# A change to a kernel

A Trainium2 kernel in raw Bass. Each change is traced through the code before it is run; then its result is given, and at the end why.

## The inputs

From the reference program:

~~~python
kernel_name = 'mk_adaln_d1_jaxref_r8_1d2f2d'
~~~

The reference program's inputs, by name, type and shape:

~~~text
L0_attn_tokens: float32 [32, 256, 128]
L0_attn_norm_w: float32 [128]
L0_attn_Wq: float32 [128, 1024]
L0_attn_Wkv: float32 [128, 2048]
L0_attn_Wout: float32 [1024, 128]
L0_attn_Wg: float32 [128, 16]
L0_ffn_Wg: float32 [128, 512]
L0_ffn_bg: float32 [512]
L0_ffn_Wu: float32 [128, 512]
L0_ffn_bu: float32 [512]
L0_ffn_Wd: float32 [512, 128]
L0_ffn_bd: float32 [128]
L0_ffn_Wq: float32 [128, 512]
L0_ffn_keys: float32 [4, 64, 2, 64]
L0_ffn_down_embed: float32 [512, 128]
L0_ffn_up_embed: float32 [512, 128]
L0_c: float32 [32, 128]
L0_wmod: float32 [128, 768]
~~~

## The kernel

This version passes the check below. Parts that the changes do not touch are left out, as marked.

~~~python
import concourse.bass as bass
from concourse import mybir
from contextlib import ExitStack
F32 = mybir.dt.float32
F32R = mybir.dt.float32r
ALU = mybir.AluOpType
ACT = mybir.ActivationFunctionType
AX_X = mybir.AxisListType.X
B, N, D = 32, 256, 128
P = 128
TB = N // P
H, DH = 16, 64
NP = H // 2
DI = H * DH
BLOCKS = TB * (TB + 1) // 2
SW = BLOCKS * P
F = 512
FC = F // P
NE = 512
EC = NE // P
RH, NK, KD, TK = 4, 64, 64, 8
NX = NE // NK
NCAND = 20
SCALE = float(DH) ** -0.5
GV = 2 * DI
VCUT = (0, 4, 10, H)
NV = len(VCUT) - 1
LN_EPS = 1e-5
RMS_EPS = 2.0 ** -23
MASKED = -1e30
LARGEST = 3e38
NW = 4
BANK = 512
NMOD = 7
SHARED = (1, 3, 5, 7)
SA, CA, GA, GD, GB, COL = range(NMOD - 1)
def program(nc, x, norm_w, Wq, Wkv, Wout, Wgate, fWg, fbg, fWu, fbu, fWd, fbd, fWq, keys,
            down, up, cond, wmod, out):
    ctx = ExitStack()
    with ctx:
        def sb(name, shape, dt=F32):
            return ctx.enter_context(nc.sbuf_tensor(name, shape, dt))
        def sem(name):
            return ctx.enter_context(nc.semaphore(name))
# ... lines 45 to 47 left out
        nw = sb("nw", [P, 1])
        nwq = sb("nwq", [P, 1])
        cT0 = sb("cT0", [P, P])
# ... lines 51 to 56 left out
        def parts(name, shape):
            return sb(name + "_high", shape, F32R), sb(name + "_low", shape, F32R)
        s_qkv = parts("s_qkv", [P, 3 * DI + H])
# ... lines 60 to 63 left out
        fwqT = sb("fwqT", [P, RH * D])
        key_sb = sb("key_sb", [NK, RH, 2 * KD])
        keyT = sb("keyT", [P, RH * NK])
        down_sb = sb("down_sb", [P, EC, D])
# ... lines 68 to 70 left out
        cT = sb("cT", [P, B])
        wmod_sb = sb("wmod_sb", [P, 6 * D])
        mod_sb = sb("mod_sb", [B, 6 * D])
# ... lines 74 to 77 left out
        mods_dram = nc.dram_tensor("mods_dram", [B, NMOD * D], F32, kind="Internal").ap()
        x_in = sb("x_in", [P, TB, D])
        x_res = sb("x_res", [P, TB, D])
        modA = sb("modA", [P, 2, D])
# ... lines 82 to 88 left out
        h1 = sb("h1", [P, TB, D])
# ... lines 90 to 132 left out
        w_qkv = spare1[:, 0:3 * DI + H]
        spare2 = fexp[:, :, :, :].rearrange("p k h e -> p (k h e)")
        w_g, w_u, w_down, w_sim = (spare2[:, n * F:(n + 1) * F] for n in range(4))
        pS = ctx.enter_context(nc.psum_tensor("pS", [P, 2, 2, BANK], F32))
        pW = [ctx.enter_context(nc.psum_tensor(f"pW{n}", [P, BANK], F32)) for n in range(NW)]
        load_c, load_wmod, load_bd, load_nw = sem("load_c"), sem("load_wmod"), sem("load_bd"), sem("load_nw")
        load_q, load_k, load_gv, load_keys = sem("load_q"), sem("load_k"), sem("load_gv"), sem("load_keys")
        load_down, load_w = sem("load_down"), sem("load_w")
        nwq_ready, qkv_high, qkv_low = sem("nwq_ready"), sem("qkv_high"), sem("qkv_low")
        const_pool, const_dve = sem("const_pool"), sem("const_dve")
        su_pe, su_act, su_dve = sem("su_pe"), sem("su_act"), sem("su_dve")
        mods_stored = sem("mods_stored")
        pick_ready = [sem(f"pick{k}_ready") for k in range(TB)]
        diag_ready = [sem(f"diag{k}_ready") for k in range(TB)]
# ... lines 147 to 152 left out
        def ev(name, n):
            s = sem(name)
            per[name] = (s, n)
            return name
        def at(name, batch, k):
            return batch * per[name][1] + k
        def S(name):
            return per[name][0]
# ... lines 161 to 164 left out
        ln1_chain, attn_chain = ev("ln1_chain", LN1_LINKS), ev("attn_chain", ATTN_LINKS)
# ... lines 166 to 203 left out
        A, Z = B - 2, B - 1
# ... lines 205 to 211 left out
        class Work:
            def __init__(self, eng, i):
                self.eng, self.i = eng, i
            def live(self, off):
                return not isinstance(self.i, int) or 0 <= self.i + off < B
            def has(self, name, k=0):
                return self.live(off_of[name, k])
            def key(self, name, k):
                return bank_of[name, k], off_of[name, k]
            def batch(self, name, k=0):
                return self.i + off_of[name, k]
            def drained(self, name, k, b):
                return drained.get((name, k, b)) if isinstance(b, int) else None
            def bank(self, name, k=0):
                job = self.drained(name, k, self.batch(name, k))
                return pW[job[0] if job else bank_of[name, k]]
# ... lines 228 to 256 left out
            def filled(self, ins, name, k=0):
                job = self.drained(name, k, self.batch(name, k))
                ins.then_inc(drain_full[job[0]] if job else S(work_full[self.key(name, k)]), 1)
            def wait_full(self, name, k=0, b=None):
                b = self.batch(name, k) if b is None else b
                job = self.drained(name, k, b)
# ... lines 263 to 267 left out
            def release(self, ins, name, k=0):
                job = self.drained(name, k, self.batch(name, k))
                ins.then_inc(drain_free[job[0]] if job else S(work_free[self.key(name, k)]), 1)
            def wait_released(self, name, k=0, b=None):
                b = self.batch(name, k) if b is None else b
                job = self.drained(name, k, b)
                if job:
                    self.eng.wait_ge(drain_free[job[0]], job[1])
                    return
                e = work_free[self.key(name, k)]
                self.eng.wait_ge(S(e), at(e, b, place[name, k] + 1))
        def cols_of(k):
            return slice(k * P, (2 * k + 1) * P)
        def den(p):
            return pS[:, p % 2, :, SW:SW + TB]
        def diag(b, k):
            return qk[:, 2 * (b - A) + k, :].rearrange("p (h t) -> p h t", h=RH)
        def turned(b, k):
            return pS[:, b - A, k, :]
        def run(eng, body, first=3, tail=1):
            for i in range(-1, first):
                body(i)
            with eng.Fori(first, B - tail) as i:
                body(i)
            for i in range(B - tail, B + 2):
                body(i)
        block = ctx.enter_context(nc.Block())
        @block.sync
        def _(sp):
            sp.dma_start(x_in[:, :, :], x[0:1].rearrange("o (k p) d -> p (o k) d", p=P)).then_inc(S(x_loaded), 16)
            sp.dma_start(nw[:, :], norm_w.rearrange("(d o) -> d o", o=1), allow_slow_non_contiguous=True).then_inc(load_nw, 16)
            for a in range(2):
                sp.dma_start(fwq_sb[:, :, a, :], fWq[:, a * RH * KD:(a + 1) * RH * KD].rearrange("d (h n) -> d h n", h=RH)).then_inc(load_keys, 16)
            sp.dma_start(key_sb[:, :, :], keys.rearrange("h k p n -> k h (p n)")).then_inc(load_keys, 16)
            sp.dma_start(w_qkv[:, 0:DI], Wq).then_inc(load_q, 16)
            sp.dma_start(w_qkv[:, DI:2 * DI], Wkv[:, 0:DI]).then_inc(load_k, 16)
            sp.dma_start(down_sb[:, :, :], down.rearrange("(c p) d -> p c d", p=P)).then_inc(load_down, 16)
            sp.dma_start(w_qkv[:, GV:GV + H], Wgate).then_inc(load_gv, 16)
            sp.dma_start(w_qkv[:, GV + H:], Wkv[:, DI:2 * DI]).then_inc(load_gv, 16)
            sp.dma_start(w_out[:, :, :], Wout.rearrange("(j p) n -> p j n", p=P)).then_inc(load_w, 16)
            sp.dma_start(w_g[:, :], fWg).then_inc(load_w, 16)
            sp.dma_start(w_u[:, :], fWu).then_inc(load_w, 16)
            sp.dma_start(b_g[:, :], fbg.rearrange("(c p) -> p c", p=P), allow_slow_non_contiguous=True).then_inc(load_w, 16)
            sp.dma_start(b_u[:, :], fbu.rearrange("(c p) -> p c", p=P), allow_slow_non_contiguous=True).then_inc(load_w, 16)
            sp.dma_start(w_d[:, :, :], fWd.rearrange("(c p) n -> p c n", p=P)).then_inc(load_w, 16)
            sp.dma_start(w_up[:, :, :], up.rearrange("(c p) n -> p c n", p=P)).then_inc(load_w, 16)
            def load_modA(b):
                sp.dma_start(modA[:, :, :].rearrange("p m d -> p (m d)"),
                             mods_dram[bass.ds(b, 1), SA * D:(CA + 1) * D].broadcast_to([P, 2 * D])).then_inc(S(modA_loaded), 16)
            def body(i):
                w = Work(sp, i)
                if w.live(2):
                    sp.wait_ge(S(xr_ready), at(xr_ready, i + 1, 1))
                    sp.dma_start(x_in[:, :, :], x[bass.ds(i + 2, 1)].rearrange("o (k p) d -> p (o k) d", p=P)).then_inc(S(x_loaded), 16)
                    if isinstance(i, int) and i == -1:
                        sp.wait_ge(su_dve, SU_LINKS)
                        sp.dma_start(mods_dram, mods[:, :, :].rearrange("b m d -> b (m d)")).then_inc(mods_stored, 16)
                        sp.wait_ge(mods_stored, 16)
                    load_modA(i + 2)
                if w.live(0):
                    if w.live(-1):
                        w.wait_released("op")
                    sp.dma_start(x_res[:, :, :], x[bass.ds(i, 1)].rearrange("o (k p) d -> p (o k) d", p=P)).then_inc(S(res_loaded), 16)
                    if w.live(-1):
                        sp.wait_ge(S(h2T_high), at(h2T_high, i - 1, 1))
                    sp.dma_start(col[:, :], mods_dram[bass.ds(i, 1), COL * D:(COL + 2) * D].rearrange("o (d m) -> d (o m)", m=2)).then_inc(S(col_loaded), 16)
                if w.live(-2):
                    w.wait_released("y")
                    sp.dma_start(out[bass.ds(i - 2, 1)].rearrange("o (k p) d -> p (o k) d", p=P), yo[:, :, :]).then_inc(S(out_stored), 16)
                if w.live(-1):
                    sp.dma_start(modC[:, :, :].rearrange("p m d -> p (m d)"),
                                 mods_dram[bass.ds(i - 1, 1), GB * D:(GB + 1) * D].broadcast_to([P, D])).then_inc(S(modC_loaded), 16)
                if w.live(0):
                    if w.live(-1):
                        sp.wait_ge(S(x2g_ready), at(x2g_ready, i - 1, 1))
                    sp.dma_start(modB[:, :, :].rearrange("p m d -> p (m d)"),
                                 mods_dram[bass.ds(i, 1), GA * D:(GD + 1) * D].broadcast_to([P, 2 * D])).then_inc(S(modB_loaded), 16)
            run(sp, body, tail=2)
            sp.wait_ge(S(out_stored), at(out_stored, B, 0))
        @block.gpsimd
        def _(pool):
# ... lines 349 to 356 left out
            def apart():
                pool.nop(nofuse=True)
# ... lines 359 to 369 left out
            def body(i):
# ... lines 371 to 385 left out
                def products(k):
                    if w.live(-2):
                        for h in range(RH):
                            ins = nc.gpsimd.tensor_tensor(
                                fsum[:, k, h], ex[:, k, h, 0:NX].unsqueeze(2).broadcast_to([P, NX, NK]),
                                ex[:, k, RH + h, :].unsqueeze(1).broadcast_to([P, NX, NK]), ALU.mult)
                        ins.then_inc(S(f_ready[k]), 1)
                def weigh(k):
                    if w.live(-2):
                        pool.wait_ge(S(masks_ready), at(masks_ready, g, k + 1))
                        for h in range(RH):
                            ins = nc.gpsimd.tensor_tensor(fexp[:, k, h, :], fexp[:, k, h, :], fsum[:, k, h].rearrange("p i j -> p (i j)"), ALU.mult)
                        ins.then_inc(S(pool_sum[k]), 1)
# ... lines 399 to 415 left out
                def rstd1():
                    if w.live(1):
                        pool.wait_ge(S(rstd1_in), at(rstd1_in, i + 1, 1))
                        apart()
                        nc.gpsimd.tensor_scalar(ve1[:, :], mv1[:, :, 1], LN_EPS, None, ALU.add).then_inc(S(pool_chain1), 1)
                        pool.wait_ge(S(pool_chain1), at(pool_chain1, i + 1, 1))
                        nc.gpsimd.tensor_tensor(rs1[:, :], ve1[:, :], expo[:, :], ALU.pow).then_inc(S(rstd1_out), 1)
                def rms1():
                    if w.live(1):
                        pool.wait_ge(S(rstd1_in), at(rstd1_in, i + 1, 2))
                        apart()
                        nc.gpsimd.tensor_scalar(me1[:, :], ms1[:, :], 1.0 / D, RMS_EPS, ALU.mult, ALU.add).then_inc(S(pool_chain1), 1)
                        pool.wait_ge(S(pool_chain1), at(pool_chain1, i + 1, 2))
                        nc.gpsimd.tensor_tensor(rr1[:, :], me1[:, :], expo[:, :], ALU.pow).then_inc(S(rstd1_out), 1)
                def rstd2():
                    if w.live(-1):
                        pool.wait_ge(S(rstd2_in), at(rstd2_in, f, 1))
                        apart()
                        nc.gpsimd.tensor_scalar(ve2[:, :], mv2[:, :, 1], LN_EPS, None, ALU.add).then_inc(S(pool_chain2), 1)
                        pool.wait_ge(S(pool_chain2), at(pool_chain2, f, 1))
                        nc.gpsimd.tensor_tensor(rs2[:, :], ve2[:, :], expo[:, :], ALU.pow).then_inc(S(rstd2_out), 1)
                def add_bias():
                    if w.live(-2):
# ... lines 439 to 442 left out
                        nc.gpsimd.tensor_tensor(x2g[:, :, :], x2[:, :, :], modB[:, 1:2, :].broadcast_to([P, TB, D]),
                                                ALU.add).then_inc(S(x2g_ready), 1)
                if isinstance(i, int) and i == 0:
                    pool.wait_ge(su_dve, SU_LINKS)
                    split_weights()
                    rstd1()
# ... lines 449 to 479 left out
        def _(act):
            act.dma_start(c_sb[:, :], cond).then_inc(load_c, 16)
            act.dma_start(wmod_sb[:, :], wmod).then_inc(load_wmod, 16)
            act.dma_start(bd_sb[:, :], fbd.rearrange("(o d) -> o d", o=1).broadcast_to([B, D])).then_inc(load_bd, 16)
            act.wait_ge(load_c, 16)
            nc.scalar.activation(c_th[:, :], c_sb[:, :], ACT.Tanh, scale=0.5).then_inc(su_act, 1)
            def key_weights():
                act.wait_ge(su_pe, 6)
                nc.scalar.copy(w_sim[:, 0:RH * NK], pW[0][:, 0:RH * NK])
                nc.scalar.copy(w_sim[:, RH * NK:2 * RH * NK], pW[1][:, 0:RH * NK]).then_inc(su_act, 1)
            def value_weights():
                act.wait_ge(load_gv, 32)
                nc.scalar.activation(s_qkv[0][:, GV:], w_qkv[:, GV:], ACT.Copy, scale=nw[:, 0:1]).then_inc(qkv_high, 1)
            def down_weights():
                act.wait_ge(su_pe, 7)
                nc.scalar.copy(w_down[:, :], pW[1][:, :]).then_inc(su_act, 1)
            def body(i):
                w = Work(act, i)
                f, g = i - 1, i - 2
                def evacuate(dst, src, name, k=0):
                    w.wait_full(name, k)
                    w.release(nc.scalar.copy(dst, src), name, k)
                def weighted(p):
                    if w.has("PV", p):
                        evacuate(aoT[:, p, :], w.bank("PV", p)[:, 0:N], "PV", p)
                def copy_transposes(p, off):
                    if w.live(off):
                        b = i + off
                        act.wait_ge(S(t_full), at(t_full, b, p + 1))
                        nc.scalar.copy(pT[:, p % 2], pS[:, p % 2, :, 0:SW]).then_inc(S(pT_ready), 1)
                def exp_scores(p):
                    if w.live(0):
                        act.wait_ge(S(max_ready), at(max_ready, i, p + 1))
                        for h in range(2):
                            for k in range(TB):
# ... lines 515 to 517 left out
                def scale_head(p):
                    if w.live(0):
                        act.wait_ge(S(coef_ready), at(coef_ready, i, p + 1))
                        for k in range(TB):
                            ins = nc.scalar.activation(p_sb[:, p % 2, 1, cols_of(k)], pS[:, p % 2, 1, cols_of(k)], ACT.Copy, scale=coef[:, p % 2, 1, k:k + 1])
                        ins.then_inc(S(p1_ready), 1)
                def queries(p):
                    if w.has("QK", p):
                        evacuate(qk[:, p % 4, :], w.bank("QK", p)[:, :], "QK", p)
# ... lines 527 to 539 left out
                def down_tanh(k):
                    if w.has("D", k):
                        w.wait_full("D", k)
                        nc.scalar.activation(d_t[:, k, :], w.bank("D", k)[:, :], ACT.Tanh, scale=0.5).then_inc(S(d_act), 1)
                def gate_up(c):
                    if w.has("GU", c):
                        w.wait_full("GU", c)
                        bank = w.bank("GU", c)
                        nc.scalar.activation(g_t[:, c, :], bank[:, 0:N], ACT.Tanh, bias=b_gh[:, c:c + 1], scale=0.5)
                        nc.scalar.activation(u_sb[:, c, :], bank[:, N:2 * N], ACT.Identity,
                                             bias=b_u[:, c:c + 1]).then_inc(S(gu_act), 1)
                def expert_exp(k):
                    if w.live(-1):
                        w.wait_released("sim", k)
                        if isinstance(i, int) and i == B:
                            act.wait_ge(S(f_ready[k]), at(f_ready[k], g, 1))
                        nc.scalar.activation(ex[:, k].rearrange("p h n -> p (h n)"), sh[:, k].rearrange("p h n -> p (h n)"),
                                             ACT.Exp)
                        if k == TB - 1:
                            act.wait_ge(S(top_d_ready), at(top_d_ready, f, 1))
                            if w.live(-2):
                                act.wait_ge(S(cand_ready), at(cand_ready, g, 1))
                            nc.scalar.activation(tops[:, :, :, :].rearrange("p a h n -> p (a h n)"), top_d[:, :, :, :].rearrange("p a h n -> p (a h n)"),
                                                 ACT.Exp).then_inc(S(tops_ready), 1)
                def total(k):
                    if w.live(-2):
                        act.wait_ge(S(wsum_ready[k]), at(wsum_ready[k], g, 1))
                        nc.scalar.activation(junk[:, :], wsum[:, k, :], ACT.Copy, accum_out=tot[:, k:k + 1]).then_inc(S(tot_ready[k]), 1)
                def rms_scale():
                    if w.live(1):
                        act.wait_ge(S(rstd1_out), at(rstd1_out, i + 1, 2))
                        for k in range(TB):
                            ins = nc.scalar.activation(xr[:, k, :], h1[:, k, :], ACT.Copy, scale=rr1[:, k:k + 1])
                        ins.then_inc(S(xr_ready), 1)
                def experts(k):
                    if w.has("ET", k):
                        evacuate(eT[:, k].rearrange("p c t -> p (c t)"), w.bank("ET", k)[:, :], "ET", k)
                def modulate_h():
                    if w.has("hT"):
                        w.wait_full("hT")
                        act.wait_ge(S(col_loaded), at(col_loaded, f, 16))
                        o = w.bank("hT")[:, 0:N]
                        nc.scalar.activation(o, o, ACT.Identity, bias=col[:, 0:1], scale=col[:, 1:2]).then_inc(S(h2T_mod), 1)
                def high_part(high, parts, name):
                    if w.has(name):
                        if name == "hT":
                            act.wait_ge(S(h2T_mod), at(h2T_mod, f, 1))
                        else:
                            w.wait_full(name)
                        nc.scalar.copy(parts[0][:, :], w.bank(name)[:, 0:N]).then_inc(S(high), 1)
                def diagonals(k):
                    act.wait_ge(S(rz_ready), at(rz_ready, g, 1))
                    for h in range(RH):
                        ins = nc.scalar.activation(diag(g, k)[:, h, :], ident[:, :], ACT.Copy, scale=rz[:, k, h:h + 1])
                    ins.then_inc(diag_ready[k], 1)
                if isinstance(i, int) and i == -1:
                    rms_scale()
                    high_part(xT_high, xT, "xT")
                    value_weights()
                    queries(0)
                    queries(1)
                    return
                if isinstance(i, int) and i == 0:
                    key_weights()
                    exp_scores(0)
                    values(0)
# ... lines 606 to 728 left out
                exp_scores(7)
                gate_up(0)
                queries(0)
                copy_transposes(6, 0)
                scale_head(7)
                queries(1)
            act.wait_ge(su_pe, 3)
            nc.scalar.copy(fwqT[:, :], pS[:, 0, 0, :]).then_inc(su_act, 1)
            act.wait_ge(su_pe, 4)
            nc.scalar.copy(keyT[:, :], pS[:, 0, 1, 0:RH * NK]).then_inc(su_act, 1)
            act.wait_ge(nwq_ready, 1)
            act.wait_ge(load_q, 16)
            nc.scalar.activation(s_qkv[0][:, 0:DI], w_qkv[:, 0:DI], ACT.Copy, scale=nwq[:, 0:1]).then_inc(qkv_high, 1)
            act.wait_ge(load_k, 16)
            nc.scalar.activation(s_qkv[0][:, DI:2 * DI], w_qkv[:, DI:2 * DI], ACT.Copy, scale=nw[:, 0:1]).then_inc(qkv_high, 1)
            run(act, body)
        @block.vector
        def _(dve):
            n_links = {ln1_chain: 0, attn_chain: 0, head_chain: 0, tail_chain: 0}
            def link(ins, chain, b):
                n_links[chain] += 1
                ins.then_inc(S(chain), 1)
                dve.wait_ge(S(chain), at(chain, b, n_links[chain]))
            def apart():
                dve.nop(nofuse=True)
            def done(chain):
                assert n_links[chain] == per[chain][1], (chain, n_links[chain])
                n_links[chain] = 0
            su = [0]
            def su_link(ins):
                su[0] += 1
                ins.then_inc(su_dve, 1)
                dve.wait_ge(su_dve, su[0])
            def stats1(b):
                dve.wait_ge(S(x_loaded), at(x_loaded, b, 16))
                for k in range(TB):
                    ins = nc.vector.bn_stats(st1[:, k, :], x_in[:, k, :])
                link(ins, ln1_chain, b)
                apart()
                for k in range(TB):
                    ins = nc.vector.bn_aggr(mv1[:, k, :], st1[:, k, :])
                ins.then_inc(S(rstd1_in), 1)
            def modulate1(b):
                dve.wait_ge(S(rstd1_out), at(rstd1_out, b, 1))
                if not isinstance(b, int) or b > 0:
                    dve.wait_ge(S(modA_loaded), at(modA_loaded, b - 1, 16))
                for k in range(TB):
                    ins = nc.vector.tensor_scalar(h1[:, k, :], x_in[:, k, :], mv1[:, k, 0:1], rs1[:, k:k + 1], ALU.subtract, ALU.mult)
                link(ins, ln1_chain, b)
                link(nc.vector.tensor_tensor(h1[:, :, :], h1[:, :, :], modA[:, 1:2, :].broadcast_to([P, TB, D]), ALU.mult), ln1_chain, b)
                link(nc.vector.tensor_tensor(h1[:, :, :], h1[:, :, :], modA[:, 0:1, :].broadcast_to([P, TB, D]), ALU.add), ln1_chain, b)
                for k in range(TB):
                    ins = nc.vector.tensor_tensor_reduce(out=sq1[:, k, :], in0=h1[:, k, :], in1=h1[:, k, :], scale=1.0, scalar=0.0,
                                                         op0=ALU.mult, op1=ALU.add, accum_out=ms1[:, k:k + 1])
                ins.then_inc(S(rstd1_in), 1)
                done(ln1_chain)
            dve.wait_ge(load_c, 16)
            dve.wait_ge(su_act, 1)
            su_link(nc.vector.scalar_tensor_tensor(out=c_silu[:, :], in0=c_th[:, :], scalar=1.0, in1=c_sb[:, :], op0=ALU.add, op1=ALU.mult))
            su_link(nc.vector.tensor_scalar(c_silu[:, :], c_silu[:, :], 0.5, None, ALU.mult))
            dve.wait_ge(su_pe, 1)
            nc.vector.tensor_copy(cT[:, :], pW[0][:, 0:B])
            su_link(nc.vector.tensor_copy(cT0[:, :], pW[0][:, 0:1].broadcast_to([P, P])))
            dve.wait_ge(load_nw, 16)
            nc.vector.tensor_scalar(nwq[:, :], nw[:, :], SCALE, None, ALU.mult).then_inc(nwq_ready, 1)
            stats1(0)
            dve.wait_ge(su_pe, 2)
            nc.vector.tensor_copy(modA[:, 0, :], pW[3][:, SA * D:(SA + 1) * D])
            su_link(nc.vector.tensor_scalar(modA[:, 1, :], pW[3][:, CA * D:(CA + 1) * D], 1.0, None, ALU.add))
            modulate1(0)
            def split_qkv(pieces):
                for lo, hi, scale in pieces:
                    ins = nc.vector.scalar_tensor_tensor(out=s_qkv[1][:, lo:hi], in0=w_qkv[:, lo:hi], scalar=scale[:, 0:1], in1=s_qkv[0][:, lo:hi],
                                                         op0=ALU.mult, op1=ALU.subtract)
                ins.then_inc(qkv_low, 1)
            dve.wait_ge(nwq_ready, 1)
            dve.wait_ge(qkv_high, 2)
            split_qkv([(0, 2 * P, nwq), (DI, DI + 2 * P, nw)])
            dve.wait_ge(su_pe, 5)
            nc.vector.tensor_copy(mod_sb[:, 0:BANK], pS[0:B, 1, 0, :])
            su_link(nc.vector.tensor_copy(mod_sb[:, BANK:6 * D], pS[0:B, 1, 1, 0:6 * D - BANK]))
            def split_rest():
                split_qkv([(2 * P, DI, nwq), (DI + 2 * P, 2 * DI, nw)])
                dve.wait_ge(qkv_high, 3)
                split_qkv([(GV, 3 * DI + H, nw)])
            def modulations():
                m6 = mod_sb[:, :].rearrange("b (m d) -> b m d", m=6)
                gates = m6[:, 2:6:3, :]
                nc.vector.tensor_copy(mods[:, SA, :], m6[:, 0, :])
                nc.vector.tensor_scalar(mods[:, CA, :], m6[:, 1, :], 1.0, None, ALU.add)
                pairs = mods[:, COL:COL + 2, :].rearrange("b m d -> b (m d)").rearrange("b (d m) -> b m d", m=2)
                nc.vector.tensor_copy(pairs[:, 0, :], m6[:, 3, :])
                nc.vector.tensor_scalar(pairs[:, 1, :], m6[:, 4, :], 1.0, None, ALU.add)
                nc.vector.tensor_scalar(sgn[:, :, :], gates, 0.0, 2.0, ALU.is_ge, ALU.mult)
                su_link(nc.vector.scalar_tensor_tensor(out=mag[:, :, :], in0=gates, scalar=-1.0, in1=gates, op0=ALU.mult, op1=ALU.max))
                su_link(nc.vector.tensor_scalar(sgn[:, :, :], sgn[:, :, :], -1.0, None, ALU.add))
                su_link(nc.vector.scalar_tensor_tensor(out=mods[:, GA:GB + 1:GB - GA, :], in0=mag[:, :, :], scalar=0.25, in1=sgn[:, :, :],
                                                       op0=ALU.max, op1=ALU.mult))
                dve.wait_ge(load_bd, 16)
                su_link(nc.vector.tensor_tensor(mods[:, GD, :], mods[:, GB, :], bd_sb[:, :], ALU.mult))
            def scale_weights():
                dve.wait_ge(load_w, 112)
                nc.vector.tensor_scalar(w_out[:, :, :], w_out[:, :, :], 0.5, None, ALU.mult)
                nc.vector.tensor_scalar(w_d[:, :, :], w_d[:, :, :], 0.5, None, ALU.mult)
                nc.vector.tensor_scalar(w_up[:, :, :], w_up[:, :, :], 0.5, None, ALU.mult)
                nc.vector.tensor_scalar(b_gh[:, :], b_g[:, :], 0.5, None, ALU.mult).then_inc(const_dve, 1)
            def body(i):
                w = Work(dve, i)
# ... lines 837 to 869 left out
                def gated_down(k):
                    if w.has("D", k):
                        dve.wait_ge(S(d_act), at(d_act, w.batch("D", k), k + 1))
                        ins = nc.vector.scalar_tensor_tensor(out=d_t[:, k, :], in0=d_t[:, k, :], scalar=1.0, in1=w.bank("D", k)[:, :],
                                                             op0=ALU.add, op1=ALU.mult)
                        w.release(ins, "D", k)
                def bias_product(c):
                    if w.has("GU", c):
                        dve.wait_ge(S(gu_act), at(gu_act, w.batch("GU", c), c + 1))
                        nc.vector.scalar_tensor_tensor(out=w.bank("GU", c)[:, 0:N], in0=w.bank("GU", c)[:, 0:N], scalar=b_g[:, c:c + 1],
                                                       in1=u_sb[:, c, :], op0=ALU.add, op1=ALU.mult).then_inc(S(gu_prod), 1)
                def gate_product(c):
                    if w.has("GU", c):
                        dve.wait_ge(S(gu_prod), at(gu_prod, w.batch("GU", c), c + 1))
                        w.release(nc.vector.scalar_tensor_tensor(out=g_t[:, c, :], in0=g_t[:, c, :], scalar=1.0, in1=w.bank("GU", c)[:, 0:N],
                                                                 op0=ALU.add, op1=ALU.mult), "GU", c)
                def low_part(high, parts, name):
                    if w.has(name):
                        dve.wait_ge(S(high), at(high, w.batch(name), 1))
                        w.release(nc.vector.tensor_tensor(parts[1][:, :], w.bank(name)[:, 0:N], parts[0][:, :], ALU.subtract), name)
                def ln1_stats():
                    if w.live(1) and not first:
                        stats1(i + 1)
                def ln1_modulate():
                    if w.live(1) and not first:
                        modulate1(i + 1)
# ... lines 896 to 914 left out
                def ln2_modulate():
                    if w.live(-1):
                        dve.wait_ge(S(rstd2_out), at(rstd2_out, f, 1))
                        for k in range(TB):
                            ins = nc.vector.tensor_scalar(h2[:, k, :], x2[:, k, :], mv2[:, k, 0:1], rs2[:, k:k + 1], ALU.subtract, ALU.mult)
                        ins.then_inc(S(h2_ready), 1)
# ... lines 921 to 968 left out
                def products(k):
                    dve.wait_ge(S(tops_ready), at(tops_ready, g, 1))
                    for h in range(RH):
                        ins = nc.vector.tensor_tensor(fsum[:, k, h], ex[:, k, h, 0:NX].unsqueeze(2).broadcast_to([P, NX, NK]),
                                                      ex[:, k, RH + h, :].unsqueeze(1).broadcast_to([P, NX, NK]), ALU.mult)
                    ins.then_inc(product_link, 1)
                    dve.wait_ge(product_link, 1)
                def pick(k, h):
                    if g == A or k == 1:
                        dve.wait_ge(S(f_ready[k]), at(f_ready[k], g, 1))
                    dve.wait_ge(S(rz_ready), at(rz_ready, g, 1))
                    row = fsum[:, k, h].rearrange("p i j -> p (i j)")
                    nc.vector.scalar_tensor_tensor(out=fexp[:, k, h, :], in0=row, scalar=top8[:, k, h, TK - 1:TK], in1=row,
                                                   op0=ALU.is_ge, op1=ALU.mult, accum_out=left[:, k, h:h + 1]).then_inc(pick_ready[k], 1)
# ... lines 983 to 989 left out
                def mix(k):
                    w.wait_released("ET", k)
                    dve.wait_ge(turned_full[k], g - A + 1)
                    o = eT[:, k].rearrange("p c t -> p (c t)")
                    nc.vector.tensor_tensor(o, o, turned(g, k), ALU.mult).then_inc(mixed_ready[k], 1)
# ... lines 995 to 1115 left out
        @block.tensor
        def _(pe):
            mm, tp = nc.tensor.matmul, nc.tensor.transpose
            pe.wait_ge(const_pool, 2)
            pe.wait_ge(su_dve, 2)
            tp(pW[0][:, 0:B], c_silu[:, :], ident[0:B, 0:B]).then_inc(su_pe, 1)
            pe.wait_ge(su_dve, 3)
            pe.wait_ge(load_wmod, 16)
            mm(pW[3][:, 0:2 * D], cT0[:, :], wmod_sb[:, 0:2 * D], start=True, stop=True).then_inc(su_pe, 1)
            pe.wait_ge(load_keys, 48)
            for h in range(RH):
                ins = tp(pS[:, 0, 0, h * D:(h + 1) * D], fwq_sb[:, h].rearrange("d p n -> d (p n)"), ident[:, :])
            ins.then_inc(su_pe, 1)
            for h in range(RH):
                ins = tp(pS[:, 0, 1, h * NK:(h + 1) * NK], key_sb[:, h, :], ident[0:NK, 0:NK])
            ins.then_inc(su_pe, 1)
            mm(pS[0:B, 1, 0, :], cT[:, :], wmod_sb[:, 0:BANK], start=True, stop=True)
            mm(pS[0:B, 1, 1, 0:6 * D - BANK], cT[:, :], wmod_sb[:, BANK:6 * D], start=True, stop=True).then_inc(su_pe, 1)
            pe.wait_ge(su_act, 3)
            for a in range(2):
                rows = slice(a * KD, (a + 1) * KD)
                for h in range(RH):
                    ins = mm(pW[a][:, h * NK:(h + 1) * NK], fwqT[rows, h * D:(h + 1) * D], keyT[rows, h * NK:(h + 1) * NK],
                             start=True, stop=True)
            ins.then_inc(su_pe, 1)
            pe.wait_ge(su_dve, 4)
            def transpose_down():
                pe.wait_ge(load_down, 16)
                pe.wait_ge(su_act, 4)
                for c in range(EC):
                    ins = tp(pW[1][:, c * P:(c + 1) * P], down_sb[:, c, :], ident[:, :])
                ins.then_inc(su_pe, 1)
            def mm3(o, lhs, rhs):
                mm(o, lhs[0], rhs[0], start=True, stop=False)
                mm(o, lhs[0], rhs[1], start=False, stop=False)
                return mm(o, lhs[1], rhs[0], start=False, stop=True)
            def cols(parts, lo, hi):
                return parts[0][:, lo:hi], parts[1][:, lo:hi]
            def body(i):
                w = Work(pe, i)
                f, g = i - 1, i - 2
                def transpose_rows(name, rows):
                    w.wait_free(name)
                    for k in range(TB):
                        ins = tp(w.bank(name)[:, k * P:(k + 1) * P], rows[:, k, :], ident[:, :])
                    w.filled(ins, name)
                def project_qk(p):
                    if w.has("QK", p):
                        if p == 0:
                            w.wait_released("xT")
                        if isinstance(i, int) and i <= 0:
                            pe.wait_ge(qkv_low, 1 if i < 0 else 2)
                        if isinstance(i, int) and i == 0 and p == 2:
                            pe.wait_ge(su_act, 5)
                        w.wait_free("QK", p)
                        bank = w.bank("QK", p)
                        mm3(bank[:, 0:N], cols(s_qkv, p * P, (p + 1) * P), cols(xT, 0, N))
                        w.filled(mm3(bank[:, N:2 * N], cols(s_qkv, DI + p * P, DI + (p + 1) * P), cols(xT, 0, N)), "QK", p)
                def project_v(n):
                    if w.has("V", n):
                        k, c = divmod(n, NV)
                        lo = GV + (H + VCUT[c] * DH if c else 0)
                        hi = GV + H + VCUT[c + 1] * DH
                        if isinstance(i, int) and i == 0:
                            pe.wait_ge(qkv_low, 3)
                            if n == 0:
                                pe.wait_ge(su_act, 4)
                        w.wait_free("V", n)
                        w.filled(mm3(w.bank("V", n)[:, 0:hi - lo], cols(xT, k * P, (k + 1) * P), cols(s_qkv, lo, hi)), "V", n)
                def scores(p):
                    if w.live(0):
                        w.wait_released("QK", p, i)
                        if p == 1 and isinstance(i, int) and i == 0:
                            pe.wait_ge(su_dve, 5)
                        if p >= 2 or not (isinstance(i, int) and i == 0):
                            pe.wait_ge(S(pT_ready), at(pT_ready, i, p - 1))
                        ps = pS[:, p % 2]
                        for h in range(2):
                            r = slice(h * DH, (h + 1) * DH)
                            mm(ps[:, h, 0:P], qk[r, p % 4, 0:P], qk[r, p % 4, N:N + P], start=True, stop=True, skip_group_check=True)
                        for h in range(2):
                            r = slice(h * DH, (h + 1) * DH)
                            ins = mm(ps[:, h, P:SW], qk[r, p % 4, P:N], qk[r, p % 4, N:2 * N], start=False, stop=True, skip_group_check=True)
                        ins.then_inc(S(s_full), 1)
                def transpose_scores(p, off):
                    if w.live(off):
                        pe.wait_ge(S(p_ready), at(p_ready, i + off, p + 1))
                        if p in SHARED:
                            pe.wait_ge(S(p1_ready), at(p1_ready, i + off, SHARED.index(p) + 1))
                        for h in range(2):
                            for b in range(BLOCKS):
                                ins = tp(pS[:, p % 2, h, b * P:(b + 1) * P], p_sb[:, p % 2, h, b * P:(b + 1) * P], ident[:, :])
                        ins.then_inc(S(t_full), 1)
# ... lines 1209 to 1225 left out
                def transpose_x():
                    if w.has("xT"):
                        pe.wait_ge(S(xr_ready), at(xr_ready, i + 1, 1))
                        transpose_rows("xT", xr)
                def transpose_h():
                    if w.has("hT"):
                        pe.wait_ge(S(h2_ready), at(h2_ready, f, 1))
                        if isinstance(i, int) and i == 1:
                            pe.wait_ge(const_pool, 4)
                        transpose_rows("hT", h2)
# ... lines 1236 to 1246 left out
                def similarity(k):
                    if w.has("sim", k):
                        if k == 0:
                            w.wait_released("hT")
                        w.wait_free("sim", k)
                        w.filled(mm3(w.bank("sim", k)[:, :], cols(h2T, k * P, (k + 1) * P), cols(s_sim, 0, 2 * RH * NK)), "sim", k)
                def project_down(k):
                    if w.has("D", k):
                        w.wait_free("D", k)
                        w.filled(mm3(w.bank("D", k)[:, :], cols(h2T, k * P, (k + 1) * P), cols(s_down, 0, NE)), "D", k)
                def gate_up(c):
                    if w.has("GU", c):
                        w.wait_free("GU", c)
                        bank = w.bank("GU", c)
                        mm3(bank[:, 0:N], cols(s_g, c * P, (c + 1) * P), cols(h2T, 0, N))
                        w.filled(mm3(bank[:, N:2 * N], cols(s_u, c * P, (c + 1) * P), cols(h2T, 0, N)), "GU", c)
# ... lines 1263 to 1284 left out
                def turn_weights(k):
                    seen = (g - A) * (RH + 1)
                    pe.wait_ge(S(pT_ready), at(pT_ready, Z, NP - 1 + g - A))
                    pe.wait_ge(diag_ready[k], g - A + 1)
                    o = turned(g, k)
# ... lines 1290 to 1299 left out
                def project_gated():
                    w.wait_free("y", 0, after=[("GU", c) for c in range(FC)], off=-2)
                    for k in range(TB):
                        o = w.bank("y")[:, k * D:(k + 1) * D]
                        for c in range(FC):
                            mm(o, g_t[:, c, k * P:(k + 1) * P], w_d[:, c, :], start=k + c == 0, stop=False, skip_group_check=True)
                def project_up(k):
                    pe.wait_ge(mixed_ready[k], g - A + 1)
                    o = w.bank("y")[:, k * D:(k + 1) * D]
                    for c in range(EC):
                        ins = mm(o, eT[:, k, c, :], w_up[:, c, :], start=False, stop=c == EC - 1, skip_group_check=True)
                    if k == TB - 1:
                        w.filled(ins, "y")
                if isinstance(i, int) and i == 0:
                    scores(0)
                    scores(1)
                    project_v(0)
                    project_v(3)
                    transpose_down()
                    project_qk(2)
                    project_qk(3)
                    project_v(1)
# ... lines 1322 to 1435 left out
                project_ffn(1)
                gate_up(0)
                project_qk(0)
                transpose_scores(6, 0)
                project_qk(1)
            run(pe, body)
LN1_LINKS, ATTN_LINKS, HEAD_LINKS, TAIL_LINKS, SU_LINKS = 4, NP, 4, 2, 9
_INS = ['L0_attn_tokens', 'L0_attn_norm_w', 'L0_attn_Wq', 'L0_attn_Wkv', 'L0_attn_Wout', 'L0_attn_Wg', 'L0_ffn_Wg',
        'L0_ffn_bg', 'L0_ffn_Wu', 'L0_ffn_bu', 'L0_ffn_Wd', 'L0_ffn_bd', 'L0_ffn_Wq', 'L0_ffn_keys', 'L0_ffn_down_embed',
        'L0_ffn_up_embed', 'L0_c', 'L0_wmod']
def kernel(**inputs):
    import numpy as _np
    import concourse.bacc as _bacc
# ... lines 1449 to 1452 left out
    for name in _INS:
        a = _np.ascontiguousarray(inputs[name])
        arrays[f"in_{name}"] = a
        args.append(nc.dram_tensor(f"in_{name}", a.shape, _mybir.dt.from_np(a.dtype), kind="ExternalInput").ap())
    out = nc.dram_tensor("out", (B, N, D), _mybir.dt.float32, kind="ExternalOutput").ap()
# ... lines 1458 to 1461 left out
~~~

## The check

Each version is built for the chip and then run in the instruction-level simulator with its race detector on. The run must end, and the outputs must be finite and agree with the reference within bounds. A version can fail by a data race, a semaphore race, a deadlock, NaN or inf, wrong values, a read of memory that it has not written, or a refusal by the build. The simulator fills memory that was never written with NaN and refuses most reads of bytes that still belong to an earlier tile.

## Change 1, to the kernel above

~~~diff
--- before.py
+++ after.py
@@ -137,6 +137,7 @@
         pW = [ctx.enter_context(nc.psum_tensor(f"pW{n}", [P, BANK], F32)) for n in range(NW)]
         load_c, load_wmod, load_bd, load_nw = sem("load_c"), sem("load_wmod"), sem("load_bd"), sem("load_nw")
         load_q, load_k, load_gv, load_keys = sem("load_q"), sem("load_k"), sem("load_gv"), sem("load_keys")
+        load_pairs, cond_ready = sem("load_pairs"), sem("cond_ready")
         load_down, load_w = sem("load_down"), sem("load_w")
         nwq_ready, qkv_high, qkv_low = sem("nwq_ready"), sem("qkv_high"), sem("qkv_low")
         const_pool, const_dve = sem("const_pool"), sem("const_dve")
@@ -296,14 +297,16 @@
         def _(sp):
             sp.dma_start(x_in[:, :, :], x[0:1].rearrange("o (k p) d -> p (o k) d", p=P)).then_inc(S(x_loaded), 16)
             sp.dma_start(nw[:, :], norm_w.rearrange("(d o) -> d o", o=1), allow_slow_non_contiguous=True).then_inc(load_nw, 16)
+            sp.dma_start(w_qkv[:, 0:2 * P], Wq[:, 0:2 * P]).then_inc(load_pairs, 16)
+            sp.dma_start(w_qkv[:, DI:DI + 2 * P], Wkv[:, 0:2 * P]).then_inc(load_pairs, 16)
             for a in range(2):
                 sp.dma_start(fwq_sb[:, :, a, :], fWq[:, a * RH * KD:(a + 1) * RH * KD].rearrange("d (h n) -> d h n", h=RH)).then_inc(load_keys, 16)
             sp.dma_start(key_sb[:, :, :], keys.rearrange("h k p n -> k h (p n)")).then_inc(load_keys, 16)
-            sp.dma_start(w_qkv[:, 0:DI], Wq).then_inc(load_q, 16)
-            sp.dma_start(w_qkv[:, DI:2 * DI], Wkv[:, 0:DI]).then_inc(load_k, 16)
-            sp.dma_start(down_sb[:, :, :], down.rearrange("(c p) d -> p c d", p=P)).then_inc(load_down, 16)
+            sp.dma_start(w_qkv[:, 2 * P:DI], Wq[:, 2 * P:DI]).then_inc(load_q, 16)
+            sp.dma_start(w_qkv[:, DI + 2 * P:2 * DI], Wkv[:, 2 * P:DI]).then_inc(load_k, 16)
             sp.dma_start(w_qkv[:, GV:GV + H], Wgate).then_inc(load_gv, 16)
             sp.dma_start(w_qkv[:, GV + H:], Wkv[:, DI:2 * DI]).then_inc(load_gv, 16)
+            sp.dma_start(down_sb[:, :, :], down.rearrange("(c p) d -> p c d", p=P)).then_inc(load_down, 16)
             sp.dma_start(w_out[:, :, :], Wout.rearrange("(j p) n -> p j n", p=P)).then_inc(load_w, 16)
             sp.dma_start(w_g[:, :], fWg).then_inc(load_w, 16)
             sp.dma_start(w_u[:, :], fWu).then_inc(load_w, 16)
@@ -487,6 +490,9 @@
                 act.wait_ge(su_pe, 6)
                 nc.scalar.copy(w_sim[:, 0:RH * NK], pW[0][:, 0:RH * NK])
                 nc.scalar.copy(w_sim[:, RH * NK:2 * RH * NK], pW[1][:, 0:RH * NK]).then_inc(su_act, 1)
+            def key_rows():
+                act.wait_ge(load_k, 16)
+                nc.scalar.activation(s_qkv[0][:, DI + 2 * P:2 * DI], w_qkv[:, DI + 2 * P:2 * DI], ACT.Copy, scale=nw[:, 0:1]).then_inc(qkv_high, 1)
             def value_weights():
                 act.wait_ge(load_gv, 32)
                 nc.scalar.activation(s_qkv[0][:, GV:], w_qkv[:, GV:], ACT.Copy, scale=nw[:, 0:1]).then_inc(qkv_high, 1)
@@ -595,8 +601,9 @@
                 if isinstance(i, int) and i == -1:
                     rms_scale()
                     high_part(xT_high, xT, "xT")
+                    key_rows()
+                    queries(0)
                     value_weights()
-                    queries(0)
                     queries(1)
                     return
                 if isinstance(i, int) and i == 0:
@@ -732,15 +739,18 @@
                 copy_transposes(6, 0)
                 scale_head(7)
                 queries(1)
+            act.wait_ge(su_pe, 1)
+            nc.scalar.copy(cT0[:, :], pW[0][:, 0:1].broadcast_to([P, P])).then_inc(cond_ready, 1)
+            act.wait_ge(nwq_ready, 1)
+            act.wait_ge(load_pairs, 32)
+            nc.scalar.activation(s_qkv[0][:, 0:2 * P], w_qkv[:, 0:2 * P], ACT.Copy, scale=nwq[:, 0:1])
+            nc.scalar.activation(s_qkv[0][:, DI:DI + 2 * P], w_qkv[:, DI:DI + 2 * P], ACT.Copy, scale=nw[:, 0:1]).then_inc(qkv_high, 1)
             act.wait_ge(su_pe, 3)
             nc.scalar.copy(fwqT[:, :], pS[:, 0, 0, :]).then_inc(su_act, 1)
             act.wait_ge(su_pe, 4)
             nc.scalar.copy(keyT[:, :], pS[:, 0, 1, 0:RH * NK]).then_inc(su_act, 1)
-            act.wait_ge(nwq_ready, 1)
             act.wait_ge(load_q, 16)
-            nc.scalar.activation(s_qkv[0][:, 0:DI], w_qkv[:, 0:DI], ACT.Copy, scale=nwq[:, 0:1]).then_inc(qkv_high, 1)
-            act.wait_ge(load_k, 16)
-            nc.scalar.activation(s_qkv[0][:, DI:2 * DI], w_qkv[:, DI:2 * DI], ACT.Copy, scale=nw[:, 0:1]).then_inc(qkv_high, 1)
+            nc.scalar.activation(s_qkv[0][:, 2 * P:DI], w_qkv[:, 2 * P:DI], ACT.Copy, scale=nwq[:, 0:1]).then_inc(qkv_high, 1)
             run(act, body)
         @block.vector
         def _(dve):
@@ -775,8 +785,18 @@
                 for k in range(TB):
                     ins = nc.vector.tensor_scalar(h1[:, k, :], x_in[:, k, :], mv1[:, k, 0:1], rs1[:, k:k + 1], ALU.subtract, ALU.mult)
                 link(ins, ln1_chain, b)
-                link(nc.vector.tensor_tensor(h1[:, :, :], h1[:, :, :], modA[:, 1:2, :].broadcast_to([P, TB, D]), ALU.mult), ln1_chain, b)
-                link(nc.vector.tensor_tensor(h1[:, :, :], h1[:, :, :], modA[:, 0:1, :].broadcast_to([P, TB, D]), ALU.add), ln1_chain, b)
+                if isinstance(b, int) and b == 0:
+                    dve.wait_ge(su_pe, 2)
+                    for k in range(TB):
+                        ins = nc.vector.scalar_tensor_tensor(out=h1[:, k, :], in0=pW[3][:, CA * D:(CA + 1) * D], scalar=1.0, in1=h1[:, k, :],
+                                                             op0=ALU.add, op1=ALU.mult)
+                    link(ins, ln1_chain, b)
+                    for k in range(TB):
+                        ins = nc.vector.tensor_tensor(h1[:, k, :], h1[:, k, :], pW[3][:, SA * D:(SA + 1) * D], ALU.add)
+                    link(ins, ln1_chain, b)
+                else:
+                    link(nc.vector.tensor_tensor(h1[:, :, :], h1[:, :, :], modA[:, 1:2, :].broadcast_to([P, TB, D]), ALU.mult), ln1_chain, b)
+                    link(nc.vector.tensor_tensor(h1[:, :, :], h1[:, :, :], modA[:, 0:1, :].broadcast_to([P, TB, D]), ALU.add), ln1_chain, b)
                 for k in range(TB):
                     ins = nc.vector.tensor_tensor_reduce(out=sq1[:, k, :], in0=h1[:, k, :], in1=h1[:, k, :], scale=1.0, scalar=0.0,
                                                          op0=ALU.mult, op1=ALU.add, accum_out=ms1[:, k:k + 1])
@@ -786,15 +806,11 @@
             dve.wait_ge(su_act, 1)
             su_link(nc.vector.scalar_tensor_tensor(out=c_silu[:, :], in0=c_th[:, :], scalar=1.0, in1=c_sb[:, :], op0=ALU.add, op1=ALU.mult))
             su_link(nc.vector.tensor_scalar(c_silu[:, :], c_silu[:, :], 0.5, None, ALU.mult))
-            dve.wait_ge(su_pe, 1)
-            nc.vector.tensor_copy(cT[:, :], pW[0][:, 0:B])
-            su_link(nc.vector.tensor_copy(cT0[:, :], pW[0][:, 0:1].broadcast_to([P, P])))
+            stats1(0)
             dve.wait_ge(load_nw, 16)
             nc.vector.tensor_scalar(nwq[:, :], nw[:, :], SCALE, None, ALU.mult).then_inc(nwq_ready, 1)
-            stats1(0)
-            dve.wait_ge(su_pe, 2)
-            nc.vector.tensor_copy(modA[:, 0, :], pW[3][:, SA * D:(SA + 1) * D])
-            su_link(nc.vector.tensor_scalar(modA[:, 1, :], pW[3][:, CA * D:(CA + 1) * D], 1.0, None, ALU.add))
+            dve.wait_ge(su_pe, 1)
+            su_link(nc.vector.tensor_copy(cT[:, :], pW[0][:, 0:B]))
             modulate1(0)
             def split_qkv(pieces):
                 for lo, hi, scale in pieces:
@@ -802,14 +818,15 @@
                                                          op0=ALU.mult, op1=ALU.subtract)
                 ins.then_inc(qkv_low, 1)
             dve.wait_ge(nwq_ready, 1)
-            dve.wait_ge(qkv_high, 2)
+            dve.wait_ge(qkv_high, 1)
             split_qkv([(0, 2 * P, nwq), (DI, DI + 2 * P, nw)])
-            dve.wait_ge(su_pe, 5)
-            nc.vector.tensor_copy(mod_sb[:, 0:BANK], pS[0:B, 1, 0, :])
-            su_link(nc.vector.tensor_copy(mod_sb[:, BANK:6 * D], pS[0:B, 1, 1, 0:6 * D - BANK]))
             def split_rest():
+                dve.wait_ge(su_pe, 5)
+                nc.vector.tensor_copy(mod_sb[:, 0:BANK], pS[0:B, 1, 0, :])
+                su_link(nc.vector.tensor_copy(mod_sb[:, BANK:6 * D], pS[0:B, 1, 1, 0:6 * D - BANK]))
+                dve.wait_ge(qkv_high, 3)
                 split_qkv([(2 * P, DI, nwq), (DI + 2 * P, 2 * DI, nw)])
-                dve.wait_ge(qkv_high, 3)
+                dve.wait_ge(qkv_high, 4)
                 split_qkv([(GV, 3 * DI + H, nw)])
             def modulations():
                 m6 = mod_sb[:, :].rearrange("b (m d) -> b m d", m=6)
@@ -1119,7 +1136,7 @@
             pe.wait_ge(const_pool, 2)
             pe.wait_ge(su_dve, 2)
             tp(pW[0][:, 0:B], c_silu[:, :], ident[0:B, 0:B]).then_inc(su_pe, 1)
-            pe.wait_ge(su_dve, 3)
+            pe.wait_ge(cond_ready, 1)
             pe.wait_ge(load_wmod, 16)
             mm(pW[3][:, 0:2 * D], cT0[:, :], wmod_sb[:, 0:2 * D], start=True, stop=True).then_inc(su_pe, 1)
             pe.wait_ge(load_keys, 48)
@@ -1129,16 +1146,18 @@
             for h in range(RH):
                 ins = tp(pS[:, 0, 1, h * NK:(h + 1) * NK], key_sb[:, h, :], ident[0:NK, 0:NK])
             ins.then_inc(su_pe, 1)
+            pe.wait_ge(su_dve, 3)
             mm(pS[0:B, 1, 0, :], cT[:, :], wmod_sb[:, 0:BANK], start=True, stop=True)
-            mm(pS[0:B, 1, 1, 0:6 * D - BANK], cT[:, :], wmod_sb[:, BANK:6 * D], start=True, stop=True).then_inc(su_pe, 1)
-            pe.wait_ge(su_act, 3)
-            for a in range(2):
-                rows = slice(a * KD, (a + 1) * KD)
-                for h in range(RH):
-                    ins = mm(pW[a][:, h * NK:(h + 1) * NK], fwqT[rows, h * D:(h + 1) * D], keyT[rows, h * NK:(h + 1) * NK],
-                             start=True, stop=True)
-            ins.then_inc(su_pe, 1)
-            pe.wait_ge(su_dve, 4)
+            def modulation_rest():
+                mm(pS[0:B, 1, 1, 0:6 * D - BANK], cT[:, :], wmod_sb[:, BANK:6 * D], start=True, stop=True).then_inc(su_pe, 1)
+            def key_products():
+                pe.wait_ge(su_act, 3)
+                for a in range(2):
+                    rows = slice(a * KD, (a + 1) * KD)
+                    for h in range(RH):
+                        ins = mm(pW[a][:, h * NK:(h + 1) * NK], fwqT[rows, h * D:(h + 1) * D], keyT[rows, h * NK:(h + 1) * NK],
+                                 start=True, stop=True)
+                ins.then_inc(su_pe, 1)
             def transpose_down():
                 pe.wait_ge(load_down, 16)
                 pe.wait_ge(su_act, 4)
@@ -1185,8 +1204,10 @@
                 def scores(p):
                     if w.live(0):
                         w.wait_released("QK", p, i)
+                        if p == 0 and isinstance(i, int) and i == 0:
+                            pe.wait_ge(su_act, 3)
                         if p == 1 and isinstance(i, int) and i == 0:
-                            pe.wait_ge(su_dve, 5)
+                            pe.wait_ge(su_dve, 4)
                         if p >= 2 or not (isinstance(i, int) and i == 0):
                             pe.wait_ge(S(pT_ready), at(pT_ready, i, p - 1))
                         ps = pS[:, p % 2]
@@ -1310,8 +1331,16 @@
                         ins = mm(o, eT[:, k, c, :], w_up[:, c, :], start=False, stop=c == EC - 1, skip_group_check=True)
                     if k == TB - 1:
                         w.filled(ins, "y")
+                if isinstance(i, int) and i == -1:
+                    transpose_x()
+                    modulation_rest()
+                    project_qk(0)
+                    pe.wait_ge(S(ln1_chain), at(ln1_chain, 0, 3))
+                    project_qk(1)
+                    return
                 if isinstance(i, int) and i == 0:
                     scores(0)
+                    key_products()
                     scores(1)
                     project_v(0)
                     project_v(3)
@@ -1439,7 +1468,7 @@
                 transpose_scores(6, 0)
                 project_qk(1)
             run(pe, body)
-LN1_LINKS, ATTN_LINKS, HEAD_LINKS, TAIL_LINKS, SU_LINKS = 4, NP, 4, 2, 9
+LN1_LINKS, ATTN_LINKS, HEAD_LINKS, TAIL_LINKS, SU_LINKS = 4, NP, 4, 2, 8
 _INS = ['L0_attn_tokens', 'L0_attn_norm_w', 'L0_attn_Wq', 'L0_attn_Wkv', 'L0_attn_Wout', 'L0_attn_Wg', 'L0_ffn_Wg',
         'L0_ffn_bg', 'L0_ffn_Wu', 'L0_ffn_bu', 'L0_ffn_Wd', 'L0_ffn_bd', 'L0_ffn_Wq', 'L0_ffn_keys', 'L0_ffn_down_embed',
         'L0_ffn_up_embed', 'L0_c', 'L0_wmod']
~~~

### Trace

1. The hunks, in diff order.
- Two semaphores are added: `load_pairs` and `cond_ready`.
- Sync queue: columns 0:2P and DI:DI+2P of `w_qkv` load first under `load_pairs`. The rest stays under `load_q` and `load_k`, and `down_sb` loads later.
- Scalar: a new `key_rows`. Body -1 runs `key_rows`, `queries(0)`, `value_weights`, `queries(1)`. The prologue gains the `cT0` copy from pW[0] and the pair activations.
- Vector: batch 0 of `modulate1` reads pW[3] directly. `stats1(0)` moves up, `cT` alone makes link 3, and the `mod_sb` copies move into `split_rest`.
- Tensor: waits on `cond_ready` and `su_dve` 3. `modulation_rest` and `key_products` become functions, `scores` gets new waits, and there is a printed body -1.
- `SU_LINKS` goes from 9 to 8.

2. Columns of `w_qkv`. The pair loads cover 0:256 and 1024:1280. `load_q` covers 256:1024, `load_k` covers 1280:2048, and the gate and value loads cover 2048:3088. There is no overlap and no hole. Two DMAs share `load_pairs`, but the only wait is the full 32, so a partial count cannot pass it.

3. `qkv_high`. Scalar makes 1 (pairs), 2 (query rest), 3 (`key_rows`) and 4 (`value_weights`). Vector waits 1 for the first split, 3 before the rest of Q and K, and 4 before GV. The first pair activation carries no increment, but the Trainium skill (ScalarE page) calls that queue strict FIFO, and the increment sits on the second one. `nwq` is ordered by `nwq_ready`. `nw` is ordered too, since Vector waited `load_nw` before that increment. Each read sees written columns.

4. `su_dve`. The silu links make 1 and 2, `cT` 3 and `mod_sb` 4. In `modulations`, `mag` makes 5, `sgn` 6, the gates 7 and `GD` 8. That equals `SU_LINKS` = 8, the value waited for by sync and the pool. `scores(1)` waits 4, which follows the Vector reads of pS[:, 1]. The count agrees.

5. `su_pe` and `su_act`. Tensor makes 1 (condition), 2 (pW[3]), 3 and 4 (the transposes), 5 (`modulation_rest`, body -1), 6 (`key_products`, body 0) and 7 (`transpose_down`). Scalar makes 1 (`c_th`), 2 (`fwqT`), 3 (`keyT`), 4 (`key_weights`) and 5 (`down_weights`). The waits 3 in `scores(0)`, 3 in `key_products` and 4 in `transpose_down` match those producers.

6. Is there a cycle before the bodies? Tensor needs `cond_ready`. Scalar gives it after `su_pe` 1, needing only `c_th` ahead of it. Vector does `stats1(0)`, `nwq`, then the `cT` copy, and in `modulate1(0)` waits `su_pe` 2, which does not depend on `cT`. Tensor needs `su_dve` 3 only after the key transposes. Scalar's pair work needs `nwq_ready`, given before `modulate1(0)`. The prologue closes without a cycle.

7. Body -1. `transpose_x` waits `xr_ready`. That needs Scalar's `rms_scale`, whose prologue waits on `su_pe` 4 and `load_q`. Tensor has already issued 4. Scalar then copies xT's high part and runs `key_rows`, then `queries(0)` waits for QK 0. `project_qk(0)` waits xT released (Vector `low_part`) and `qkv_low` 1, given before Vector's body. Now `value_weights` stands behind `queries(0)`, so `qkv_high` 4 depends on xT's `low_part`. If Vector called `split_rest` before that `low_part`, this would be a cycle. The call site is left out.

8. `split_rest` also has to make `su_dve` 4 before `scores(1)`. If it were called after work on scores 1, that would block too. This call site is equally unseen. The printed lines show no cycle: `scores(0)` and `key_products` need nothing from `split_rest`.

9. pW[0] and pW[1] for the moved `key_products`. Could xT, QK 0 or QK 1 of body -1 still sit there? Before the change the key products were written before all bodies and read by `key_weights` in Scalar's body 0, after the transposes and projections of body -1. Had any of those jobs used pW[0] or pW[1], it would have destroyed the products of a version that passes. They therefore use pW[2] and pW[3], and the bank table is not touched. Later users keep `su_act` 4 and 5: `project_v(0)`, `transpose_down` and `project_qk(2)`.

10. pW[3], whose old guard was `pe.wait_ge(su_dve, 4)`. `modulate1(0)` now reads it in links 3 (multiply) and 4 (add). The chain is stats 1, subtract 2, multiply 3, add 4. The new Tensor wait is `at(ln1_chain, 0, 3)` = 3, which by itself leaves the add uncovered. Does the overwrite race with the add? Vector waits for link 4 before the square reduction that increments `rstd1_in` to 2. Pool `rms1` waits on that, Scalar `rms_scale` waits `rstd1_out` 2, and Tensor's `transpose_x` waits `xr_ready`. Every pW[3] write in body -1 therefore follows the add. The weak wait is redundant.

11. New operands. `scalar_tensor_tensor` takes in0 from PSUM and in1 from SBUF, and the add has one PSUM input; one is allowed for Vector. Both widths are 128. The in-place use of `h1` has the same pattern in and out, and links separate the steps. `modA` is no longer needed for batch 0; batch 1 waits for `modA_loaded`.

12. pS. `fwqT` and `keyT` are read from pS[:, 0] and `scores(0)` waits `su_act` 3. The removed wait before the bodies is replaced there. `modulation_rest` writes pS[0:B, 1, 1], read after `su_pe` 5. The earlier matmul in pS[:, 1, 0] also finished, since matmuls complete in program order.

13. pW[0] after `su_pe` 1. Scalar runs `nc.scalar.copy(cT0[:, :], pW[0][:, 0:1]...)` and Vector runs `tensor_copy(cT[:, :], pW[0][:, 0:B])`. Nothing orders these two reads. The Trainium skill's PSUM page counts two engines reading one bank and quadrant at once as a collision. Data is not at risk by read against read, but the bank is. In time, Scalar waits only for the transpose, whereas Vector first has two `bn_stats`, a link, two `bn_aggr`, the `norm_w` load and `nwq`. The reads probably fall apart by several hundred nanoseconds, though no semaphore says so. Whether the detector objects to unordered reads is not shown.

14. Later write of pW[0]: `key_products` comes after Tensor has seen both `cond_ready` and `su_dve` 3. Both readers are finished. `cT0` and `cT` are likewise written before their matmuls.

15. Weighing. Counts, columns and the moved guards all close. The riskiest new access is the pair of pW[0] reads in step 13, which would give a bank conflict if read-read pairs are judged by order. Next is the unseen call site of `split_rest`, which would give a deadlock. The riskiest overwrite, pW[3], is closed by the `xr_ready` wait. The forecast is a pass, with a bank conflict as the leading alternative.

Verdict before the run: it passes the check (chance of passing: 72 in 100).

### Result

The version failed with a data race.

~~~text
PsumBankConflict: PSUM bank conflict (core 0): DVE READ(pW0) and the earlier Activation READ(pW0) both use PSUM bank 4, partitions 0-31, and nothing orders them: the earlier instruction is Activation instruction #5 and engine DVE is only synchronized with Activation instructions through #4.
Prior Instruction I-512 : ACT TensorCopy wait:S[su_pe]>=1 out=[dt.float32@cT0_set:[[128, 128], [1, 128]]] in=[dt.float32@pW0_set:[[512, 128], [0, 128]]]  update:S[cond_ready]++1
Current Instruction I-1459 : DVE TensorCopy wait:S[su_pe]>=1 out=[dt.float32@cT_set:[[32, 128], [1, 32]]] in=[dt.float32@pW0_set:[[512, 128], [1, 32]]]  update:S[su_dve]++1
~~~

## Trying a fix

Step 13 found this: I-512 is Scalar's `cT0` copy, I-1459 Vector's `cT` copy, both released by `su_pe` 1, on bank 4, partitions 0-31. Vector knows Activation only through #4. It must wait for `cond_ready`, which #5 itself increments.

~~~diff
--- before.py
+++ after.py
@@ -811,4 +811,5 @@
             nc.vector.tensor_scalar(nwq[:, :], nw[:, :], SCALE, None, ALU.mult).then_inc(nwq_ready, 1)
             dve.wait_ge(su_pe, 1)
+            dve.wait_ge(cond_ready, 1)
             su_link(nc.vector.tensor_copy(cT[:, :], pW[0][:, 0:B]))
             modulate1(0)
~~~

`cond_ready` reaches 1 when Scalar's read of `pW[0]` completes, so Vector's read then follows it. Scalar needs only `c_th` and `su_pe` 1 before that, nothing from the waiting Vector copy, so no cycle arises. No count changes, and Tensor's wait on the same semaphore still holds. What remains is the left-out call site of `split_rest`, which could hide a deadlock at `scores(1)`; a pass is still the likelier outcome. Chance of passing: 85 in 100.

The patched version passed the check.

The run confirms that `split_rest`'s left-out call site hides no deadlock in the simulator; the patched version was not run on a chip. The patch cures the fault. It gives up only the freedom of the two reads to overlap, which the bank does not allow, and of Vector's read to come first, and leaves the `su_pe` 1 wait before it redundant. Scalar waiting for `su_dve` 3 before its copy would order them too, but would put `cT0` behind `stats1(0)`.

## Why change 1 failed

The rule that decides the case is in the message and in the Trainium skill's PSUM page: two engines on one bank and quadrant must be ordered, reads against reads included. A shared wait on the producer orders each reader after the transpose, not one reader after the other. Before the change Vector made both copies itself, in one queue.

A chip has no guard here: overlapping reads would raise `PSUM_COLLISION` and mostly return wrong data. Whether the two would overlap in time, with `stats1(0)` and the `load_nw` wait ahead of the Vector copy, was not run.

The trace in hindsight. Step 13 went wrong after it had named the rule. It had both reads and the collision rule, yet its sentence "Data is not at risk by read against read" is false: the same page says that colliding reads return wrong data. It then leaned on an unmeasured gap of "several hundred nanoseconds" and left open whether the detector judges by order. Step 15 turned that into a pass. Elapsed time closes nothing for a race detector. The printed waits settled it: before the `cT` copy Vector's only wait on Scalar is `su_act` 1, and in the failing version `cond_ready` was waited for by Tensor alone.

Step 9 argues indirectly: that the jobs of body -1 avoid pW[0] and pW[1] is drawn from the earlier kernel passing, since `bank_of` is left out. Step 8's `split_rest` call site is also unseen. The patched version passed in the simulator with both as they stand, so neither is a fault there.

Step 3 cites the wrong page: the PSUM page is where Scalar's queue is called strict FIFO. Its counts hold.

Steps 4, 5 and 10 hold: `SU_LINKS` is 8, and `xr_ready` covers the add that `at(ln1_chain, 0, 3)` misses.

To carry over. When a change puts two accesses of one PSUM bank and quadrant on different engines, look for a semaphore path between them, in either direction, even if both only read. A shared wait on the producer and a likely gap in time do not order them.
